# A change to a kernel

A Trainium2 kernel in raw Bass. Each change is traced through the code before it is run; then its result is given, and at the end why.

## The inputs

The reference program's inputs, by name, type and shape:

~~~text
x: float32 [16, 112, 112, 96]
L0_conv_qkv_w: float32 [96, 288]
L0_conv_qkv_b: float32 [288]
L0_conv_proj_w: float32 [96, 96]
L0_conv_proj_b: float32 [96]
L0_conv_rel_bias: float32 [169, 3]
L0_conv_ln1_g: float32 [96]
L0_conv_ln1_b: float32 [96]
L0_conv_ln2_g: float32 [96]
L0_conv_ln2_b: float32 [96]
L0_conv_fc1_w: float32 [96, 384]
L0_conv_fc1_b: float32 [384]
L0_conv_fc2_w: float32 [384, 96]
L0_conv_fc2_b: float32 [96]
L1_conv_dw_kernel: float32 [3, 3, 1, 96]
L1_conv_dw_bias: float32 [96]
L1_conv_pw_kernel: float32 [1, 1, 96, 96]
L1_conv_pw_bias: float32 [96]
L1_conv_gamma: float32 [96]
L1_conv_beta: float32 [96]
L1_conv_moving_mean: float32 [96]
L1_conv_moving_var: float32 [96]
~~~

## The kernel

This version passes the check below. Parts that the changes do not touch are left out, as marked.

~~~python
from contextlib import ExitStack
import numpy as np
import concourse.bass as bass
from concourse import mybir
ALU = mybir.AluOpType
ACT = mybir.ActivationFunctionType
F32 = mybir.dt.float32
AX_X = mybir.AxisListType.X
WS, SHIFT = 7, 3
NT = WS * WS
HW, C, HEADS = 112, 96, 3
HD = C // HEADS
NWIN = HW // WS
TOK = WS * HW
PT_ = WS * NWIN
HALF = TOK // 2
HID = 4 * C
MC = HID // 128
PAIRS = NWIN // 2
GROUPS = [(0, 3), (3, 3), (6, 2)]
HEAD_ORDER = ((0, 1, 2), (2, 0, 1))
HALVES = ((0, 4), (4, 3))
SCALE = float(HD) ** -0.5
LN_EPS, BN_EPS = 1e-4, 1e-3
MASKED = -100.0
MAP_W = HW + 2
AREA = 10
AREAS = 5
TOP_ROWS, LOW_ROWS = 5, 2
LOOP_FIRST = 6
KEYS = 4 * 16
UNROLL = 4
def swin_conv_kernel(nc, x, qkv_w, qkv_b, proj_w, proj_b, rel_bias_rt, ln1_g, ln1_b, ln2_g, ln2_b,
                     fc1_w, fc1_b, fc2_w, fc2_b, dw_kernel, dw_bias, pw_kernel, pw_bias, gamma, beta,
                     moving_mean, moving_var, eye, rolled_eye, mask, head_blocks, out):
    B = x.shape[0]
    NS = B * NWIN
    LOOPS = (NS - 3 - LOOP_FIRST) // UNROLL
    x_chunks = x.rearrange("b h (c j) f -> (b h c) (j f)", j=WS)
    out_rows = out.rearrange("b h w f -> (b h) w f")
    def nth(strip, tiles, tile):
        if isinstance(strip, int) and strip > NS - 1:
            return tiles * NS
        return tiles * strip + tile + 1
    def wait(eng, sem, count):
        if isinstance(count, int) and count <= 0:
            return
        eng.wait_ge(sem, count)
    def has(strip):
        return not isinstance(strip, int) or 0 <= strip < NS
    def start(value, most):
        if isinstance(value, int):
            return value
        return nc.s_assert_within(value, 0, most,
                                  skip_runtime_bounds_check_because="it follows from the strip's number")
    def steps(eng, step, first=-2):
        for t in range(first, LOOP_FIRST):
            step(t, t % UNROLL)
        with eng.Fori(0, LOOPS) as it:
            for u in range(UNROLL):
                step(it * UNROLL + (LOOP_FIRST + u), (LOOP_FIRST + u) % UNROLL)
        for t in range(LOOP_FIRST + UNROLL * LOOPS, NS + 4):
            step(t, t % UNROLL)
    def is_zero(value, period):
        return 1 - (value + period - 1) // period
    def area_of_strip(s):
        k = s % NWIN
        own = k % 2 + (k + 1) // NWIN + is_zero(s % (2 * NWIN), 2 * NWIN) * 3 \
            + is_zero((s + NWIN) % (2 * NWIN), 2 * NWIN) * 4
        return own * AREA
    def area_below_strip(s):
        k = (s + 1) % NWIN
        below = k % 2 + (k + 1) // NWIN + is_zero((s + 1) % (2 * NWIN), 2 * NWIN) * 4 \
            + is_zero((s + 1 + NWIN) % (2 * NWIN), 2 * NWIN) * 3
        return below * AREA
    with ExitStack() as ctx:
        def sb(name, *shape):
            return ctx.enter_context(nc.sbuf_tensor(name, list(shape), F32))
        def sem(name):
            return ctx.enter_context(nc.semaphore(name))
# ... lines 81 to 88 left out
        wpw = sb("wpw", C + 1, C)
# ... lines 90 to 94 left out
        x_in = sb("x_in", PT_, 4, WS, C)
        xn = sb("xn", PT_, WS, C)
        x1 = sb("x1", PT_, WS, C)
        x1n = sb("x1n", PT_, WS, C)
# ... lines 99 to 103 left out
        prob = sb("prob", 128, PAIRS * HEADS, 64)
        vbd = sb("vbd", 128, 2, NWIN * C + HD)
        probT = sb("probT", 128, 4, 3, 128)
        attnT = sb("attnT", C + 1, NT, NWIN)
        x1T = sb("x1T", C, TOK)
        hT = sb("hT", 128, MC, TOK)
        acc = sb("acc", C + 1, WS, HW)
        ymap = sb("ymap", C, AREAS * AREA, MAP_W)
        smax = sb("smax", 128, PAIRS * HEADS)
        ssum = sb("ssum", 128, PAIRS * HEADS)
        srec = sb("srec", 128, PAIRS * HEADS)
        ln = [{name: sb(f"{name}{i}", PT_, *shape) for name, shape in
               (("stats", (WS, 6)), ("sum", (WS,)), ("diff", (WS,)), ("dev", (WS,)), ("between", (WS,)),
                ("within", (WS,)), ("minus_mean", (WS,)), ("var_eps", (WS,)), ("rstd", (WS,)),
                ("offset", (WS,)))} for i in (1, 2)]
        bank = [ctx.enter_context(nc.psum_tensor(f"bank{i}", [128, 512], F32)) for i in range(8)]
# ... lines 120 to 125 left out
        xt_psum, q_psum, k_psum, v_psum = sem("xt_psum"), sem("q_psum"), sem("k_psum"), sem("v_psum")
        s_psum, pt_psum, o_psum, proj_psum = sem("s_psum"), sem("pt_psum"), sem("o_psum"), sem("proj_psum")
        x1t_psum, h_psum, y_psum, yt_psum = sem("x1t_psum"), sem("h_psum"), sem("y_psum"), sem("yt_psum")
        pw_psum = sem("pw_psum")
        xt_ready, q_ready, k_copied, exp_done = sem("xt_ready"), sem("q_ready"), sem("k_copied"), sem("exp_done")
        pt_ready, o_ready, x1t_ready = sem("pt_ready"), sem("o_ready"), sem("x1t_ready")
        h_ready, ymap_ready, out_ready = sem("h_ready"), sem("ymap_ready"), sem("out_ready")
        xn_ready, x1n_ready = sem("xn_ready"), sem("x1n_ready")
        s_biased, max_ready, sum_done, rec_ready = sem("s_biased"), sem("max_ready"), sem("sum_done"), sem("rec_ready")
        v_ready, y_ready, x1_ready = sem("v_ready"), sem("y_ready"), sem("x1_ready")
        stats_done = [sem("stats1_done"), sem("stats2_done")]
        parts_done = [sem("parts1_done"), sem("parts2_done")]
        halves_done = [sem("halves1_done"), sem("halves2_done")]
        ln_ready = [sem("ln1_ready"), sem("ln2_ready")]
        top_done, low_done = sem("top_done"), sem("low_done")
        shifted, p_ready = sem("shifted"), sem("p_ready")
        rstd_done = [sem("rstd1_done"), sem("rstd2_done")]
        scale_ready = [sem("scale1_ready"), sem("scale2_ready")]
        bias0 = hT[:, 0, 0:HEADS * NT]
        maskt = hT[:, 1, 0:4 * NT].rearrange("p (a b m) -> p a b m", a=2, b=2)
        pw_raw = hT[0:C, 2, 0:C]
        qkv_raw = hT[0:C, 2, C:4 * C]
        proj_row = hT[0:1, 2, 4 * C:5 * C]
        w1_raw = x1T[:, 0:HID]
        rows = x1[0:1].rearrange("p j f -> p (j f)")
# ... lines 151 to 156 left out
        def _(sp):
# ... lines 158 to 167 left out
            for dst, src in const:
                sp.dma_start(dst, src).then_inc(const_loaded, 16)
            for dst, src in ((proj_b_row, proj_b), (pw_b_row, pw_bias), (gamma_row, gamma), (beta_row, beta),
                             (mean_row, moving_mean), (var_row, moving_var)):
                sp.dma_start(dst, src.rearrange("(u f) -> u f", u=1)).then_inc(rows_loaded, 16)
            def load(t, phase):
                s = t + 3
                if not has(s):
                    return
                slot = (phase + 3) % UNROLL
                wait(sp, x1_ready, nth(t - 1, 2, 1))
                image, k = s // NWIN, s % NWIN
                first = (image * HW + k * WS + SHIFT) * NWIN
# ... lines 181 to 185 left out
            def spread_keys(t):
                if not has(t + 1):
                    return
                wait(sp, s_psum, nth(t, 3, 2))
                wait(sp, k_copied, nth(t + 1, 2, 1))
                for h, part in ((0, 1), (1, 2), (2, 0), (2, 3)):
                    hp = slice(h * HD, (h + 1) * HD)
                    sp.dma_start(kbd[hp, part, :], kT[hp, :]).then_inc(k_ready, 16)
            def store(t, phase):
                i = t - 4
                if not has(i):
                    return
                slot = phase % 2
                wait(sp, out_ready, nth(i, 2, 1))
                image, k = i // NWIN, (i + 1) % NWIN
                top = image * HW + k * WS + 2
                low = image * HW + (k + 1) % NWIN * WS
                for row, at, n in ((top, 0, TOP_ROWS), (low, TOP_ROWS, LOW_ROWS)):
                    sp.dma_start(out_rows[bass.ds(start(row, B * HW - n), n)].rearrange("r w f -> w r f"),
                                 o_tile[:, slot, at:at + n]).then_inc(out_stored[slot], 16)
            def step(t, phase):
                load(t, phase)
                spread_keys(t)
                store(t, phase)
# ... lines 210 to 229 left out
        def _(pe):
# ... lines 231 to 244 left out
            def scores(t):
                if not has(t):
                    return
                wait(pe, q_ready, nth(t, 2, 1))
                wait(pe, k_ready, KEYS * nth(t, 1, 0))
                for g, (first, n) in enumerate(GROUPS):
                    if g == 0:
                        wait(pe, xt_ready, nth(t + 1, 2, 1))
                    elif g == 1:
                        wait(pe, y_ready, nth(t - 2, 2, 1))
                    else:
                        wait(pe, ymap_ready, nth(t - 2, 2, 1))
                    for p in range(n):
                        for side in range(2):
                            w = 2 * (first + p) + side
                            mm = pe.matmul(bank[g][64 * side:64 * side + 64, p * HEADS * NT:(p + 1) * HEADS * NT],
                                           qT[:, w * NT:w * NT + 64],
                                           kbd[:, 1 - (first + p) % 2:4 - (first + p) % 2, w * NT:(w + 1) * NT],
                                           start=True, stop=True)
                    mm.then_inc(s_psum, 1)
            def queries_keys(t):
                if not has(t + 1):
                    return
                wait(pe, xt_ready, nth(t + 1, 2, 1))
                for u in range(2):
                    if u == 0:
                        wait(pe, pt_ready, nth(t - 1, 4, 1))
                    else:
                        wait(pe, ymap_ready, nth(t - 2, 2, 0))
                    pe.matmul(bank[3 + u][0:C, 0:HALF], wqkv[:, 0:C], xT[:, 8 * u:8 * u + 8, 0, 0:NT],
                              start=True, stop=True).then_inc(q_psum, 1)
                for u in range(2):
                    if u == 0:
                        wait(pe, x1_ready, nth(t - 1, 2, 0))
                    else:
                        wait(pe, o_ready, nth(t - 1, 2, 1))
                    pe.matmul(bank[5 + u][0:C, 0:HALF], wqkv[:, C:2 * C], xT[:, 8 * u:8 * u + 8, 0, 0:NT],
                              start=True, stop=True).then_inc(k_psum, 1)
            def values(t):
                if not has(t + 1):
                    return
                for i in range(4):
                    if i < 2:
                        wait(pe, s_biased, nth(t, 3, i + 1))
                    else:
                        wait(pe, q_ready, nth(t + 1, 2, i - 2))
                    for j in range(4):
                        w = 4 * i + j
                        mm = pe.matmul(bank[1 + i][:, j * C:(j + 1) * C], xT[:, w], wqkv[:, 2 * C:3 * C],
                                       start=True, stop=True)
                    mm.then_inc(v_psum, 1)
            def turn_x1(t):
                if not has(t - 1):
                    return
                wait(pe, x1n_ready, nth(t - 1, 1, 0))
                for i, (js, b) in enumerate(((range(0, 4), 7), (range(4, 7), 0))):
                    if i == 0:
                        wait(pe, x1_ready, nth(t - 1, 2, 1))
                        wait(pe, out_ready, nth(t - 4, 2, 0))
                    else:
                        wait(pe, s_biased, nth(t, 3, 0))
                        wait(pe, out_ready, nth(t - 4, 2, 1))
                    for a, j in enumerate(js):
                        mm = pe.transpose(bank[b][0:C, a * PT_:(a + 1) * PT_], x1n[:, j, :], ident[0:PT_, 0:PT_])
                    mm.then_inc(x1t_psum, 1)
            def mlp(t):
                if not has(t - 1):
                    return
                for i in range(2 * MC):
                    half, m = i // MC, i % MC
                    first, n = ((0, 4), (4, 3))[half]
                    if m == 0:
                        wait(pe, x1t_ready, nth(t - 1, 2, half))
                    if i < 2:
                        wait(pe, k_copied, nth(t + 1, 2, i))
                    elif i == 2:
                        wait(pe, x1t_ready, nth(t - 1, 2, 0))
                    else:
                        wait(pe, h_ready, nth(t - 1, 6, i - 3))
                    pe.matmul(bank[5 + i % 3][:, 0:n * PT_], w1[:, m * 128:(m + 1) * 128],
                              x1T[:, first * PT_:(first + n) * PT_], start=True, stop=True).then_inc(h_psum, 1)
                for half, (first, n) in enumerate(((0, 4), (4, 3))):
                    wait(pe, h_ready, nth(t - 1, 6, 3 * half + 2))
                    if half == 0:
                        wait(pe, x1t_ready, nth(t - 1, 2, 1))
                    else:
                        wait(pe, v_ready, nth(t + 1, 4, 0))
                    for a in range(n):
                        j = first + a
                        for m in range(MC):
                            mm = pe.matmul(bank[half][0:PT_, a * C:(a + 1) * C], hT[:, m, j * PT_:(j + 1) * PT_],
                                           w2[:, m, :], start=(m == 0), stop=(m == MC - 1))
                    mm.then_inc(y_psum, 1)
            def turn_probs(t, d):
                wait(pe, p_ready, nth(t, 3, (2 * d + 1) // 3))
                if d < 3:
                    wait(pe, v_ready, nth(t + 1, 4, d + 1))
                else:
                    wait(pe, pt_ready, nth(t, 4, 0))
                b = bank[(2, 3, 4, 2)[d]]
                for i, slot in enumerate((0, 4, 2)):
                    mm = pe.transpose(b[:, i * 128:(i + 1) * 128], prob[:, 6 * d + slot:6 * d + slot + 2, :], ident[:])
                mm.then_inc(pt_psum, 1)
            def weigh_values(t, phase, d):
                if d == 0:
                    wait(pe, v_ready, nth(t, 4, 3))
                    wait(pe, h_ready, nth(t - 1, 6, 3))
                if d == 2:
# ... lines 353 to 363 left out
                if d % 2:
                    mm.then_inc(o_psum, 1)
            def attend(t, phase):
                if not has(t):
                    return
                turn_probs(t, 0)
                turn_probs(t, 1)
                turn_probs(t, 2)
                weigh_values(t, phase, 0)
                turn_probs(t, 3)
                for d in range(1, 4):
                    weigh_values(t, phase, d)
            def turn_x(t):
                if not has(t + 2):
                    return
                wait(pe, xn_ready, nth(t + 2, 1, 0))
                for i, (js, perm, b) in enumerate(((range(3, 7), ident[0:PT_, 0:PT_], 7),
                                                   (range(0, 3), roll[:], 0))):
                    if i == 0:
                        wait(pe, h_ready, nth(t - 1, 6, 5))
                    else:
                        wait(pe, y_ready, nth(t - 1, 2, 0))
                    for a, j in enumerate(js):
                        mm = pe.transpose(bank[b][0:C, a * PT_:(a + 1) * PT_], xn[:, j, :], perm)
                    mm.then_inc(xt_psum, 1)
            def pointwise(t):
                if not has(t - 4):
                    return
                wait(pe, top_done, nth(t - 4, 9, 8))
                wait(pe, low_done, nth(t - 4, 9, 8))
                for i, ((first, n), b) in enumerate(zip(HALVES, (7, 0))):
                    if i == 0:
                        wait(pe, x1_ready, nth(t - 1, 2, 1))
                    else:
                        wait(pe, s_biased, nth(t, 3, 0))
                    wait(pe, out_ready, nth(t - 5, 2, i))
                    for a in range(n):
                        mm = pe.matmul(bank[b][0:HW, a * C:(a + 1) * C], acc[:, first + a, :], wpw[:],
                                       start=True, stop=True)
                    mm.then_inc(pw_psum, 1)
            def turn_y(t):
                if not has(t - 1):
                    return
                for i, (first, n, b) in enumerate(((0, 4, 4), (4, 3, 2))):
                    wait(pe, y_ready, nth(t - 1, 2, i))
                    wait(pe, pt_ready, nth(t, 4, i + 2))
                    for a in range(n):
                        mm = pe.transpose(bank[b][0:C, a * PT_:(a + 1) * PT_], x1[:, first + a, :],
                                          ident[0:PT_, 0:PT_])
                    mm.then_inc(yt_psum, 1)
            def project(t):
                if not has(t):
                    return
                wait(pe, o_ready, nth(t, 2, 1))
                for i, (first, n, b) in enumerate(((0, 4, 5), (4, 3, 7))):
                    if i == 1:
                        wait(pe, xt_ready, nth(t + 2, 2, 0))
                    for a in range(n):
                        j = first + a
                        col = j - SHIFT if j >= SHIFT else j - SHIFT + WS
                        mm = pe.matmul(bank[b][0:PT_, a * C:(a + 1) * C],
                                       attnT[:, col * WS:(col + 1) * WS, :], wproj[:],
                                       start=True, stop=True)
                    mm.then_inc(proj_psum, 1)
            def step(t, phase):
                scores(t)
                queries_keys(t)
                pointwise(t)
                values(t)
                turn_x1(t)
                mlp(t)
                attend(t, phase)
                turn_x(t)
                turn_y(t)
                project(t)
            steps(pe, step)
        @block.scalar
        def _(act):
            act.wait_ge(dve_set, 14)
            act.wait_ge(pool_cleared, 2)
            def exps(t, g):
                if not has(t):
                    return
                first, n = GROUPS[g]
                wait(act, shifted, nth(t, 3, g))
                p = prob[:, HEADS * first:HEADS * (first + n), 0:NT]
                act.activation(p, p, ACT.Exp).then_inc(exp_done, 1)
            def queries_keys(t):
                if not has(t + 1):
                    return
                wait(act, s_psum, nth(t, 3, 2))
                for u in range(2):
                    wait(act, q_psum, nth(t + 1, 2, u))
                    act.activation(qT[:, u * HALF:(u + 1) * HALF], bank[3 + u][0:C, 0:HALF], ACT.Identity,
                                   bias=bqkv[:, 0:1], scale=SCALE).then_inc(q_ready, 1)
                wait(act, k_ready, KEYS * nth(t, 1, 0))
                for u in range(2):
                    wait(act, k_psum, nth(t + 1, 2, u))
                    act.activation(kT[:, u * HALF:(u + 1) * HALF], bank[5 + u][0:C, 0:HALF], ACT.Identity,
                                   bias=bqkv[:, 1:2]).then_inc(k_copied, 1)
            def outputs(t, phase):
                if not has(t - 4):
                    return
                slot = phase % 2
                wait(act, out_stored[slot], 32 * ((t - 4) // 2))
                for i, ((first, n), b) in enumerate(zip(HALVES, (7, 0))):
                    wait(act, pw_psum, nth(t - 4, 2, i))
                    act.copy(o_tile[:, slot, first:first + n],
                             bank[b][0:HW, 0:n * C].rearrange("p (r f) -> p r f", r=n)).then_inc(out_ready, 1)
            def normalise(which, s, dst, src, ready):
                b = ln[which]
                wait(act, scale_ready[which], nth(s, 1, 0))
                for j in range(WS):
                    last = act.activation(dst[:, j], src[:, j], ACT.Identity, bias=b["offset"][:, j:j + 1],
                                          scale=b["rstd"][:, j:j + 1])
                last.then_inc(ready, 1)
            def x1_turned(t):
                if not has(t - 1):
                    return
                wait(act, h_psum, nth(t - 2, 6, 5))
                for i, (first, n, b) in enumerate(((0, 4, 7), (4, 3, 0))):
                    wait(act, x1t_psum, nth(t - 1, 2, i))
                    act.copy(x1T[:, first * PT_:(first + n) * PT_], bank[b][0:C, 0:n * PT_]).then_inc(x1t_ready, 1)
            def gelus(t):
                if not has(t - 1):
                    return
                wait(act, y_psum, nth(t - 2, 2, 1))
                for i in range(2 * MC):
                    half, m = i // MC, i % MC
                    first, n = ((0, 4), (4, 3))[half]
                    wait(act, h_psum, nth(t - 1, 6, i))
                    act.activation(hT[:, m, first * PT_:(first + n) * PT_], bank[5 + i % 3][:, 0:n * PT_],
                                   ACT.Gelu_apprx_tanh, bias=bfc1[:, m:m + 1]).then_inc(h_ready, 1)
            def probs_turned(t):
                if not has(t):
                    return
                wait(act, o_psum, nth(t - 1, 2, 1))
                for d in range(4):
                    wait(act, pt_psum, nth(t, 4, d))
                    act.copy(probT[:, d].rearrange("p i n -> p (i n)"), bank[(2, 3, 4, 2)[d]][:, 0:384])\
                        .then_inc(pt_ready, 1)
            def attention_out(t):
# ... lines 506 to 509 left out
                for u in range(2):
# ... lines 511 to 516 left out
                    if u == 1:
                        last = act.copy(dst[:, 0, far:], src[:, 7, far:])
                    last.then_inc(o_ready, 1)
            def x_turned(t):
                if not has(t + 2):
                    return
                wait(act, v_psum, nth(t + 1, 4, 3))
                for i, (first, n, b) in enumerate(((0, 4, 7), (4, 3, 0))):
                    wait(act, xt_psum, nth(t + 2, 2, i))
                    src = bank[b][0:C, 0:n * PT_].rearrange("p (n w) -> p n w", w=NWIN)
                    src = src.unsqueeze(1).broadcast_to([C, 2, n * WS, NWIN])
                    dst = xT[:].rearrange("p w d n -> p d n w")[:, :, first * WS:(first + n) * WS, :]
                    act.copy(dst, src).then_inc(xt_ready, 1)
            def into_map(t, phase):
                if not has(t - 1):
# ... lines 532 to 541 left out
                for i, ((first, n), b) in enumerate(zip(HALVES, (4, 2))):
                    wait(act, yt_psum, nth(s, 2, i))
                    src = bank[b][0:C, 0:n * PT_].rearrange("p (j r c) -> p j r c", j=n, r=WS)
                    for r0, nr, row in parts:
                        dst = ymap[:, bass.ds(start(row, AREAS * AREA - nr), nr), 1:1 + HW].rearrange("p r (c j) -> p j r c", j=WS)
                        last = act.activation(dst[:, first:first + n], src[:, :, r0:r0 + nr, :], ACT.Relu,
                                              bias=cols[:, 4:5])
                    last.then_inc(ymap_ready, 1)
            def step(t, phase):
                queries_keys(t)
                outputs(t, phase)
                if has(t - 1):
                    wait(act, x1t_psum, nth(t - 2, 2, 1))
                    normalise(1, t - 1, x1n, x1, x1n_ready)
                exps(t, 0)
                exps(t, 1)
                x1_turned(t)
                exps(t, 2)
                gelus(t)
                if has(t + 2):
                    wait(act, xt_psum, nth(t + 1, 2, 1))
                    normalise(0, t + 2, xn, x_in[:, (phase + 2) % UNROLL], xn_ready)
                probs_turned(t)
                attention_out(t)
                x_turned(t)
                into_map(t, phase)
            steps(act, step)
        @block.vector
        def _(dve):
# ... lines 571 to 575 left out
            dve.wait_ge(pe_set, 1)
            dve.tensor_tensor(bfc1[:], bank[1][:, 0:MC], bfc1[:], ALU.add).then_inc(dve_set, 1)
            dve.tensor_tensor(bqkv[:], bank[0][0:C, 0:3], bqkv[:], ALU.add).then_inc(dve_set, 1)
            dve.wait_ge(dve_set, 3)
            dve.tensor_scalar(bqkv[:, 0:1], bqkv[:, 0:1], SCALE, None, ALU.mult).then_inc(dve_set, 1)
            dve.tensor_scalar(wqkv[:], qkv_raw, cols[:, 0:1], None, ALU.mult).then_inc(dve_set, 1)
            dve.wait_ge(pe_set, 2)
            dve.tensor_tensor(proj_row, bank[3][0:1, 0:C], proj_b_row, ALU.add).then_inc(dve_set, 1)
            dve.tensor_scalar(w1[:], w1_raw, cols[:, 2:3], None, ALU.mult).then_inc(dve_set, 1)
            dve.tensor_scalar(var_eps, var_row, BN_EPS, None, ALU.add).then_inc(dve_set, 1)
            dve.wait_ge(pool_set, 1)
            dve.tensor_tensor(inv_row, std_row, gamma_row, ALU.mult).then_inc(dve_set, 1)
            dve.tensor_tensor(row_a, bank[2][0:1, 0:C], pw_b_row, ALU.add).then_inc(dve_set, 1)
            dve.wait_ge(dve_set, 10)
            dve.tensor_tensor(row_b, row_a, mean_row, ALU.subtract).then_inc(dve_set, 1)
            dve.wait_ge(dve_set, 11)
            dve.tensor_tensor(row_a, row_b, inv_row, ALU.mult).then_inc(row_step := sem("row_step"), 1)
            dve.wait_ge(row_step, 1)
            dve.tensor_tensor(pw_row, row_a, beta_row, ALU.add).then_inc(dve_set, 1)
            dve.wait_ge(pe_set, 3)
            dve.tensor_tensor(wpw[0:C], bank[4][0:C, 0:C], pw_raw, ALU.mult).then_inc(dve_set, 1)
            dve.wait_ge(bias_doubled, 16)
            for last_strip in range(2):
                for p in range(PAIRS):
                    m = maskt[:, last_strip, p // (PAIRS - 1)]
                    for i, h in enumerate(HEAD_ORDER[p % 2]):
                        last = dve.tensor_tensor(table[:, last_strip, HEADS * p + i], bias0[:, h * NT:(h + 1) * NT],
                                                 m, ALU.add)
            last.then_inc(dve_set, 1)
            dve.wait_ge(dve_set, 14)
            dve.wait_ge(pool_cleared, 2)
            dve.wait_ge(row_moved, 32)
            def add_bias(t, phase, g):
                if not has(t):
                    return
                first, n = GROUPS[g]
                if g == 0:
                    wait(dve, pt_psum, nth(t - 1, 4, 3))
                wait(dve, s_psum, nth(t, 3, g))
                which = (t % NWIN + 1) // NWIN if phase == UNROLL - 1 else 0
                bias = (table[:, which] if isinstance(which, int) else table[:, bass.ds(start(which, 1), 1)].squeeze(1))
                dst = prob[:, HEADS * first:HEADS * (first + n), 0:NT]
                dve.tensor_tensor(dst,
                                  bank[g][:, 0:n * HEADS * NT].rearrange("p (a m) -> p a m", m=NT),
                                  bias[:, HEADS * first:HEADS * (first + n)],
                                  ALU.add).then_inc(s_biased, 1)
            def find_max(t, g):
                if not has(t):
                    return
                first, n = GROUPS[g]
                at = slice(HEADS * first, HEADS * (first + n))
                wait(dve, s_biased, nth(t, 3, g))
                dve.tensor_reduce(smax[:, at], prob[:, at, 0:NT], AX_X, ALU.max).then_inc(max_ready, 1)
            def add_up(t, g):
                if not has(t):
                    return
                first, n = GROUPS[g]
                at = slice(HEADS * first, HEADS * (first + n))
                wait(dve, exp_done, nth(t, 3, g))
                p = prob[:, HEADS * first:HEADS * (first + n), 0:NT]
                dve.tensor_reduce(ssum[:, at], p, AX_X, ALU.add).then_inc(sum_done, 1)
                wait(dve, sum_done, nth(t, 3, g))
                dve.reciprocal(srec[:, at], ssum[:, at]).then_inc(rec_ready, 1)
            def tap(t, i):
                c = t - 3
                if not has(c):
                    return
                dy, dx = i // 3 - 1, i % 3
                top = area_below_strip(c) + 1 + dy
                low = top + TOP_ROWS + ((c + 1) % NWIN + 1) // NWIN
                if i == 0:
                    wait(dve, ymap_ready, nth(c + 1, 2, 1))
                    wait(dve, pw_psum, nth(t - 4, 2, 1))
                for row, at, n, done in ((top, 0, TOP_ROWS, top_done), (low, TOP_ROWS, LOW_ROWS, low_done)):
                    src = ymap[:, bass.ds(start(row, AREAS * AREA - n), n), dx:dx + HW]
                    dst = acc[0:C, at:at + n, :]
                    if i == 0:
                        dve.tensor_scalar(dst, src, taps[:, 0:1], None, ALU.mult).then_inc(done, 1)
                    else:
                        wait(dve, done, nth(c, 9, i - 1))
                        dve.scalar_tensor_tensor(out=dst, in0=src, scalar=taps[:, i:i + 1], in1=dst,
                                                 op0=ALU.mult, op1=ALU.add).then_inc(done, 1)
            def values(t, phase, i):
                if not has(t + 1):
                    return
                wait(dve, o_psum, nth(t - 1, 2, 1))
                wait(dve, v_psum, nth(t + 1, 4, i))
                dst = vbd[:, (phase + 1) % 2, 4 * i * C:4 * (i + 1) * C].rearrange("p (w f) -> p w f", w=4)
                dve.tensor_tensor(dst, bank[1 + i][:, 0:4 * C].rearrange("p (w f) -> p w f", w=4), heads[:],
                                  ALU.mult).then_inc(v_ready, 1)
            def norm_stats(which, s, src, eps):
                b = ln[which]
                for j in range(WS):
                    last = dve.bn_stats(b["stats"][:, j], src[:, j])
                last.then_inc(stats_done[which], 1)
                st = b["stats"]
                wait(dve, stats_done[which], nth(s, 1, 0))
                dve.tensor_tensor(b["sum"][:], st[:, :, 1], st[:, :, 4], ALU.add)
                dve.tensor_tensor(b["diff"][:], st[:, :, 1], st[:, :, 4], ALU.subtract)
                dve.tensor_tensor(b["dev"][:], st[:, :, 2], st[:, :, 5], ALU.add).then_inc(parts_done[which], 1)
                wait(dve, parts_done[which], nth(s, 1, 0))
                dve.tensor_scalar(b["minus_mean"][:], b["sum"][:], -0.5, None, ALU.mult)
                dve.scalar_tensor_tensor(out=b["between"][:], in0=b["diff"][:], scalar=0.25, in1=b["diff"][:],
                                         op0=ALU.mult, op1=ALU.mult)
                dve.tensor_scalar(b["within"][:], b["dev"][:], 1.0 / C, eps, ALU.mult, ALU.add)\
                    .then_inc(halves_done[which], 1)
                wait(dve, halves_done[which], nth(s, 1, 0))
                dve.tensor_tensor(b["var_eps"][:], b["between"][:], b["within"][:], ALU.add)\
                    .then_inc(ln_ready[which], 1)
            def norm_x(t, phase):
                if not has(t + 2):
                    return
                slot = (phase + 2) % UNROLL
                wait(dve, xn_ready, nth(t + 1, 1, 0))
                wait(dve, x_loaded[slot], 32 * ((t + 2) // UNROLL + 1))
                norm_stats(0, t + 2, x_in[:, slot], LN_EPS)
            def add_x1(t):
                if not has(t - 1):
                    return
                wait(dve, x1n_ready, nth(t - 1, 1, 0))
                wait(dve, x1_ready, nth(t - 1, 2, 1))
                for i, (first, n) in enumerate(((0, 4), (4, 3))):
                    wait(dve, y_psum, nth(t - 1, 2, i))
                    js = slice(first, first + n)
                    dve.tensor_tensor(x1[:, js], bank[i][0:PT_, 0:n * C].rearrange("p (j f) -> p j f", j=n),
                                      x1[:, js], ALU.add).then_inc(y_ready, 1)
            def add_x(t, phase):
                if not has(t):
                    return
                wait(dve, yt_psum, nth(t - 1, 2, 1))
                for i, (first, n, b) in enumerate(((0, 4, 5), (4, 3, 7))):
                    wait(dve, proj_psum, nth(t, 2, i))
                    js = slice(first, first + n)
                    dve.tensor_tensor(x1[:, js], bank[b][0:PT_, 0:n * C].rearrange("p (j f) -> p j f", j=n),
                                      x_in[:, phase, js], ALU.add).then_inc(x1_ready, 1)
                wait(dve, x1_ready, nth(t, 2, 1))
                norm_stats(1, t, x1, LN_EPS)
            def step(t, phase):
                for g in range(3):
                    add_bias(t, phase, g)
                for g in range(3):
                    find_max(t, g)
                tap(t, 0)
                tap(t, 1)
                values(t, phase, 0)
                values(t, phase, 1)
                add_up(t, 0)
                add_up(t, 1)
                values(t, phase, 2)
                values(t, phase, 3)
                add_up(t, 2)
                norm_x(t, phase)
                tap(t, 2)
                tap(t, 3)
                add_x1(t)
                for i in range(4, 9):
                    tap(t, i)
                add_x(t, phase)
            steps(dve, step)
        @block.gpsimd
        def _(pool):
            pool.memset(bias0, 0.0).then_inc(pool_cleared, 1)
            pool.memset(mh_row, -0.5)
            pool.memset(minus_half[:], -0.5)
# ... lines 740 to 743 left out
            pool.memset(qT[:, TOK:], 0.0)
            pool.memset(ymap[:], 0.0).then_inc(pool_cleared, 1)
            pool.wait_ge(pool_cleared, 2)
            pool.wait_ge(dve_set, 8)
            pool.tensor_tensor(std_row, var_eps, mh_row, ALU.pow).then_inc(pool_set, 1)
            def shift(t, g):
                if not has(t):
                    return
                first, n = GROUPS[g]
                wait(pool, max_ready, nth(t, 3, g))
                p = prob[:, HEADS * first:HEADS * (first + n), 0:NT]
                m = smax[:, HEADS * first:HEADS * (first + n)].unsqueeze(2).broadcast_to([128, HEADS * n, NT])
                pool.tensor_tensor(p, p, m, ALU.subtract).then_inc(shifted, 1)
            def divide(t, g):
                if not has(t):
                    return
                first, n = GROUPS[g]
                wait(pool, rec_ready, nth(t, 3, g))
                p = prob[:, HEADS * first:HEADS * (first + n), 0:NT]
                r = srec[:, HEADS * first:HEADS * (first + n)].unsqueeze(2).broadcast_to([128, HEADS * n, NT])
                pool.tensor_tensor(p, p, r, ALU.mult).then_inc(p_ready, 1)
            def root(which, s):
                b = ln[which]
                wait(pool, ln_ready[which], nth(s, 1, 0))
                pool.tensor_tensor(b["rstd"][:], b["var_eps"][:], minus_half[0:PT_], ALU.pow)\
                    .then_inc(rstd_done[which], 1)
                wait(pool, rstd_done[which], nth(s, 1, 0))
                pool.tensor_tensor(b["offset"][:], b["minus_mean"][:], b["rstd"][:], ALU.mult)\
                    .then_inc(scale_ready[which], 1)
            def step(t, phase):
                if has(t - 1):
                    root(1, t - 1)
                shift(t, 0)
                shift(t, 1)
                shift(t, 2)
                for g in range(3):
                    divide(t, g)
                if has(t + 2):
                    root(0, t + 2)
            steps(pool, step)
_F = "float32"
_BLOCK = "L0_conv_"
_CONV = "L1_conv_"
_INS = ([_BLOCK + n for n in ("qkv_w", "qkv_b", "proj_w", "proj_b", "rel_bias", "ln1_g", "ln1_b", "ln2_g", "ln2_b",
                              "fc1_w", "fc1_b", "fc2_w", "fc2_b")]
# ... lines 789 to 813 left out
def kernel(**inputs):
# ... lines 815 to 818 left out
    def give(name, a):
        a = np.ascontiguousarray(a)
        arrays[name] = a
        args.append(nc.dram_tensor(name, a.shape, mybir.dt.from_np(a.dtype), kind="ExternalInput").ap())
# ... lines 823 to 838 left out
    args.append(nc.dram_tensor("out_0", shape, F32, kind="ExternalOutput").ap())
# ... lines 840 to 843 left out
~~~

## The check

Each version is built for the chip and then run in the instruction-level simulator with its race detector on. The run must end, and the outputs must be finite and agree with the reference within bounds. A version can fail by a data race, a semaphore race, a deadlock, NaN or inf, wrong values, a read of memory that it has not written, or a refusal by the build. The simulator fills memory that was never written with NaN and refuses most reads of bytes that still belong to an earlier tile. The race detector takes semaphore waits and drains, with what follows from them, as order. Queue order serves between TensorE's matmuls and transposes, except in the row-tile case below; on another engine it does not order a compute instruction's write after an earlier compute instruction's read, whatever the distance. It also counts as data races, when nothing orders them, two engines on one PSUM bank and 32-partition quadrant, reads included; two matmuls from different row tiles of one tiling mode into one bank and quadrant; and two Pool instructions in which different Q7 cores both read or both write the same 16 partitions, the cores being counted from each operand's start partition. A wait on an engine's compute instruction covers its earlier compute instructions. Most reads of SBUF or PSUM bytes last written under another tensor's name are refused, padding included.

## Change 1, to the kernel above

~~~diff
--- before.py
+++ after.py
@@ -27,6 +27,7 @@
 AREA = 10
 AREAS = 5
 TOP_ROWS, LOW_ROWS = 5, 2
+ACT_NORM = 4
 LOOP_FIRST = 6
 KEYS = 4 * 16
 UNROLL = 4
@@ -107,7 +108,7 @@
         attnT = sb("attnT", C + 1, NT, NWIN)
         x1T = sb("x1T", C, TOK)
         hT = sb("hT", 128, MC, TOK)
-        acc = sb("acc", C + 1, WS, HW)
+        acc = sb("acc", C + 1, 2, WS, HW)
         ymap = sb("ymap", C, AREAS * AREA, MAP_W)
         smax = sb("smax", 128, PAIRS * HEADS)
         ssum = sb("ssum", 128, PAIRS * HEADS)
@@ -141,6 +142,7 @@
         shifted, p_ready = sem("shifted"), sem("p_ready")
         rstd_done = [sem("rstd1_done"), sem("rstd2_done")]
         scale_ready = [sem("scale1_ready"), sem("scale2_ready")]
+        xn_rest, x1n_rest = sem("xn_rest"), sem("x1n_rest")
         bias0 = hT[:, 0, 0:HEADS * NT]
         maskt = hT[:, 1, 0:4 * NT].rearrange("p (a b m) -> p a b m", a=2, b=2)
         pw_raw = hT[0:C, 2, 0:C]
@@ -271,6 +273,7 @@
                         wait(pe, pt_ready, nth(t - 1, 4, 1))
                     else:
                         wait(pe, ymap_ready, nth(t - 2, 2, 0))
+                        wait(pe, v_ready, nth(t, 4, 3))
                     pe.matmul(bank[3 + u][0:C, 0:HALF], wqkv[:, 0:C], xT[:, 8 * u:8 * u + 8, 0, 0:NT],
                               start=True, stop=True).then_inc(q_psum, 1)
                 for u in range(2):
@@ -280,10 +283,10 @@
                         wait(pe, o_ready, nth(t - 1, 2, 1))
                     pe.matmul(bank[5 + u][0:C, 0:HALF], wqkv[:, C:2 * C], xT[:, 8 * u:8 * u + 8, 0, 0:NT],
                               start=True, stop=True).then_inc(k_psum, 1)
-            def values(t):
+            def values(t, tiles):
                 if not has(t + 1):
                     return
-                for i in range(4):
+                for i in tiles:
                     if i < 2:
                         wait(pe, s_biased, nth(t, 3, i + 1))
                     else:
@@ -297,21 +300,20 @@
                 if not has(t - 1):
                     return
                 wait(pe, x1n_ready, nth(t - 1, 1, 0))
+                wait(pe, x1n_rest, nth(t - 1, 1, 0))
                 for i, (js, b) in enumerate(((range(0, 4), 7), (range(4, 7), 0))):
                     if i == 0:
                         wait(pe, x1_ready, nth(t - 1, 2, 1))
-                        wait(pe, out_ready, nth(t - 4, 2, 0))
                     else:
                         wait(pe, s_biased, nth(t, 3, 0))
-                        wait(pe, out_ready, nth(t - 4, 2, 1))
                     for a, j in enumerate(js):
                         mm = pe.transpose(bank[b][0:C, a * PT_:(a + 1) * PT_], x1n[:, j, :], ident[0:PT_, 0:PT_])
                     mm.then_inc(x1t_psum, 1)
-            def mlp(t):
+            def hidden(t, half):
                 if not has(t - 1):
                     return
-                for i in range(2 * MC):
-                    half, m = i // MC, i % MC
+                for i in range(MC * half, MC * (half + 1)):
+                    m = i % MC
                     first, n = ((0, 4), (4, 3))[half]
                     if m == 0:
                         wait(pe, x1t_ready, nth(t - 1, 2, half))
@@ -323,8 +325,12 @@
                         wait(pe, h_ready, nth(t - 1, 6, i - 3))
                     pe.matmul(bank[5 + i % 3][:, 0:n * PT_], w1[:, m * 128:(m + 1) * 128],
                               x1T[:, first * PT_:(first + n) * PT_], start=True, stop=True).then_inc(h_psum, 1)
+            def second_layer(t):
+                if not has(t - 1):
+                    return
                 for half, (first, n) in enumerate(((0, 4), (4, 3))):
                     wait(pe, h_ready, nth(t - 1, 6, 3 * half + 2))
+                    wait(pe, out_ready, nth(t - 4, 2, half))
                     if half == 0:
                         wait(pe, x1t_ready, nth(t - 1, 2, 1))
                     else:
@@ -377,6 +383,7 @@
                 if not has(t + 2):
                     return
                 wait(pe, xn_ready, nth(t + 2, 1, 0))
+                wait(pe, xn_rest, nth(t + 2, 1, 0))
                 for i, (js, perm, b) in enumerate(((range(3, 7), ident[0:PT_, 0:PT_], 7),
                                                    (range(0, 3), roll[:], 0))):
                     if i == 0:
@@ -386,19 +393,19 @@
                     for a, j in enumerate(js):
                         mm = pe.transpose(bank[b][0:C, a * PT_:(a + 1) * PT_], xn[:, j, :], perm)
                     mm.then_inc(xt_psum, 1)
-            def pointwise(t):
+            def pointwise(t, phase):
                 if not has(t - 4):
                     return
                 wait(pe, top_done, nth(t - 4, 9, 8))
                 wait(pe, low_done, nth(t - 4, 9, 8))
-                for i, ((first, n), b) in enumerate(zip(HALVES, (7, 0))):
+                for i, ((first, n), b) in enumerate(zip(HALVES, (0, 1))):
                     if i == 0:
-                        wait(pe, x1_ready, nth(t - 1, 2, 1))
-                    else:
-                        wait(pe, s_biased, nth(t, 3, 0))
+                        wait(pe, x1t_ready, nth(t - 1, 2, 1))
+                    else:
+                        wait(pe, v_ready, nth(t + 1, 4, 0))
                     wait(pe, out_ready, nth(t - 5, 2, i))
                     for a in range(n):
-                        mm = pe.matmul(bank[b][0:HW, a * C:(a + 1) * C], acc[:, first + a, :], wpw[:],
+                        mm = pe.matmul(bank[b][0:HW, a * C:(a + 1) * C], acc[:, phase % 2, first + a, :], wpw[:],
                                        start=True, stop=True)
                     mm.then_inc(pw_psum, 1)
             def turn_y(t):
@@ -428,10 +435,14 @@
             def step(t, phase):
                 scores(t)
                 queries_keys(t)
-                pointwise(t)
-                values(t)
+                values(t, (0, 1))
                 turn_x1(t)
-                mlp(t)
+                values(t, (2,))
+                hidden(t, 0)
+                values(t, (3,))
+                pointwise(t, phase)
+                hidden(t, 1)
+                second_layer(t)
                 attend(t, phase)
                 turn_x(t)
                 turn_y(t)
@@ -448,7 +459,7 @@
                 wait(act, shifted, nth(t, 3, g))
                 p = prob[:, HEADS * first:HEADS * (first + n), 0:NT]
                 act.activation(p, p, ACT.Exp).then_inc(exp_done, 1)
-            def queries_keys(t):
+            def queries(t):
                 if not has(t + 1):
                     return
                 wait(act, s_psum, nth(t, 3, 2))
@@ -456,6 +467,9 @@
                     wait(act, q_psum, nth(t + 1, 2, u))
                     act.activation(qT[:, u * HALF:(u + 1) * HALF], bank[3 + u][0:C, 0:HALF], ACT.Identity,
                                    bias=bqkv[:, 0:1], scale=SCALE).then_inc(q_ready, 1)
+            def keys(t):
+                if not has(t + 1):
+                    return
                 wait(act, k_ready, KEYS * nth(t, 1, 0))
                 for u in range(2):
                     wait(act, k_psum, nth(t + 1, 2, u))
@@ -466,14 +480,14 @@
                     return
                 slot = phase % 2
                 wait(act, out_stored[slot], 32 * ((t - 4) // 2))
-                for i, ((first, n), b) in enumerate(zip(HALVES, (7, 0))):
+                for i, ((first, n), b) in enumerate(zip(HALVES, (0, 1))):
                     wait(act, pw_psum, nth(t - 4, 2, i))
                     act.copy(o_tile[:, slot, first:first + n],
                              bank[b][0:HW, 0:n * C].rearrange("p (r f) -> p r f", r=n)).then_inc(out_ready, 1)
             def normalise(which, s, dst, src, ready):
                 b = ln[which]
                 wait(act, scale_ready[which], nth(s, 1, 0))
-                for j in range(WS):
+                for j in range(ACT_NORM):
                     last = act.activation(dst[:, j], src[:, j], ACT.Identity, bias=b["offset"][:, j:j + 1],
                                           scale=b["rstd"][:, j:j + 1])
                 last.then_inc(ready, 1)
@@ -484,12 +498,12 @@
                 for i, (first, n, b) in enumerate(((0, 4, 7), (4, 3, 0))):
                     wait(act, x1t_psum, nth(t - 1, 2, i))
                     act.copy(x1T[:, first * PT_:(first + n) * PT_], bank[b][0:C, 0:n * PT_]).then_inc(x1t_ready, 1)
-            def gelus(t):
+            def gelus(t, half):
                 if not has(t - 1):
                     return
                 wait(act, y_psum, nth(t - 2, 2, 1))
-                for i in range(2 * MC):
-                    half, m = i // MC, i % MC
+                for i in range(MC * half, MC * (half + 1)):
+                    m = i % MC
                     first, n = ((0, 4), (4, 3))[half]
                     wait(act, h_psum, nth(t - 1, 6, i))
                     act.activation(hT[:, m, first * PT_:(first + n) * PT_], bank[5 + i % 3][:, 0:n * PT_],
@@ -548,16 +562,17 @@
                                               bias=cols[:, 4:5])
                     last.then_inc(ymap_ready, 1)
             def step(t, phase):
-                queries_keys(t)
-                outputs(t, phase)
+                queries(t)
                 if has(t - 1):
                     wait(act, x1t_psum, nth(t - 2, 2, 1))
                     normalise(1, t - 1, x1n, x1, x1n_ready)
-                exps(t, 0)
-                exps(t, 1)
+                keys(t)
                 x1_turned(t)
-                exps(t, 2)
-                gelus(t)
+                for g in range(3):
+                    exps(t, g)
+                gelus(t, 0)
+                outputs(t, phase)
+                gelus(t, 1)
                 if has(t + 2):
                     wait(act, xt_psum, nth(t + 1, 2, 1))
                     normalise(0, t + 2, xn, x_in[:, (phase + 2) % UNROLL], xn_ready)
@@ -636,7 +651,7 @@
                 dve.tensor_reduce(ssum[:, at], p, AX_X, ALU.add).then_inc(sum_done, 1)
                 wait(dve, sum_done, nth(t, 3, g))
                 dve.reciprocal(srec[:, at], ssum[:, at]).then_inc(rec_ready, 1)
-            def tap(t, i):
+            def tap(t, phase, i):
                 c = t - 3
                 if not has(c):
                     return
@@ -645,10 +660,10 @@
                 low = top + TOP_ROWS + ((c + 1) % NWIN + 1) // NWIN
                 if i == 0:
                     wait(dve, ymap_ready, nth(c + 1, 2, 1))
-                    wait(dve, pw_psum, nth(t - 4, 2, 1))
+                    wait(dve, pw_psum, nth(t - 5, 2, 1))
                 for row, at, n, done in ((top, 0, TOP_ROWS, top_done), (low, TOP_ROWS, LOW_ROWS, low_done)):
                     src = ymap[:, bass.ds(start(row, AREAS * AREA - n), n), dx:dx + HW]
-                    dst = acc[0:C, at:at + n, :]
+                    dst = acc[0:C, (phase + 1) % 2, at:at + n, :]
                     if i == 0:
                         dve.tensor_scalar(dst, src, taps[:, 0:1], None, ALU.mult).then_inc(done, 1)
                     else:
@@ -687,12 +702,14 @@
                     return
                 slot = (phase + 2) % UNROLL
                 wait(dve, xn_ready, nth(t + 1, 1, 0))
+                wait(dve, xn_rest, nth(t + 1, 1, 0))
                 wait(dve, x_loaded[slot], 32 * ((t + 2) // UNROLL + 1))
                 norm_stats(0, t + 2, x_in[:, slot], LN_EPS)
             def add_x1(t):
                 if not has(t - 1):
                     return
                 wait(dve, x1n_ready, nth(t - 1, 1, 0))
+                wait(dve, x1n_rest, nth(t - 1, 1, 0))
                 wait(dve, x1_ready, nth(t - 1, 2, 1))
                 for i, (first, n) in enumerate(((0, 4), (4, 3))):
                     wait(dve, y_psum, nth(t - 1, 2, i))
@@ -715,21 +732,20 @@
                     add_bias(t, phase, g)
                 for g in range(3):
                     find_max(t, g)
-                tap(t, 0)
-                tap(t, 1)
+                tap(t, phase, 0)
                 values(t, phase, 0)
+                tap(t, phase, 1)
                 values(t, phase, 1)
-                add_up(t, 0)
-                add_up(t, 1)
+                tap(t, phase, 2)
                 values(t, phase, 2)
+                for g in range(3):
+                    add_up(t, g)
+                norm_x(t, phase)
                 values(t, phase, 3)
-                add_up(t, 2)
-                norm_x(t, phase)
-                tap(t, 2)
-                tap(t, 3)
+                tap(t, phase, 3)
                 add_x1(t)
                 for i in range(4, 9):
-                    tap(t, i)
+                    tap(t, phase, i)
                 add_x(t, phase)
             steps(dve, step)
         @block.gpsimd
@@ -762,7 +778,7 @@
                 p = prob[:, HEADS * first:HEADS * (first + n), 0:NT]
                 r = srec[:, HEADS * first:HEADS * (first + n)].unsqueeze(2).broadcast_to([128, HEADS * n, NT])
                 pool.tensor_tensor(p, p, r, ALU.mult).then_inc(p_ready, 1)
-            def root(which, s):
+            def root(which, s, dst, src, done):
                 b = ln[which]
                 wait(pool, ln_ready[which], nth(s, 1, 0))
                 pool.tensor_tensor(b["rstd"][:], b["var_eps"][:], minus_half[0:PT_], ALU.pow)\
@@ -770,16 +786,22 @@
                 wait(pool, rstd_done[which], nth(s, 1, 0))
                 pool.tensor_tensor(b["offset"][:], b["minus_mean"][:], b["rstd"][:], ALU.mult)\
                     .then_inc(scale_ready[which], 1)
+                for j in range(ACT_NORM, WS):
+                    last = pool.tensor_scalar(dst[:, j], src[:, j], b["minus_mean"][:, j:j + 1],
+                                              b["rstd"][:, j:j + 1], ALU.add, ALU.mult)
+                last.then_inc(done, 1)
             def step(t, phase):
                 if has(t - 1):
-                    root(1, t - 1)
+                    wait(pool, x1t_psum, nth(t - 2, 2, 1))
+                    root(1, t - 1, x1n, x1, x1n_rest)
                 shift(t, 0)
                 shift(t, 1)
                 shift(t, 2)
                 for g in range(3):
                     divide(t, g)
                 if has(t + 2):
-                    root(0, t + 2)
+                    wait(pool, xt_psum, nth(t + 1, 2, 1))
+                    root(0, t + 2, xn, x_in[:, (phase + 2) % UNROLL], xn_rest)
             steps(pool, step)
 _F = "float32"
 _BLOCK = "L0_conv_"
~~~

### Trace

1. The diff, hunk by hunk.
   - Constant `ACT_NORM = 4`.
   - `acc` becomes `[C+1, 2, WS, HW]`, which adds 7*112*4 = 3136 bytes per partition.
   - Semaphores `xn_rest` and `x1n_rest` are added.
   - PE `queries_keys` gains a `v_ready` wait before bank 4.
   - PE `values` takes a tile list.
   - `turn_x1` gains `x1n_rest` and loses both `out_ready` waits (banks 7, 0).
   - `mlp` splits into `hidden` (banks 5, 6, 7) and `second_layer` (banks 0, 1, with new `out_ready` waits).
   - `turn_x` gains `xn_rest`.
   - `pointwise` moves from banks 7, 0 to banks 0, 1, with new waits and an `acc` slot; the PE order changes.
   - ACT `queries_keys` splits, `normalise` does 4 of 7 columns, `outputs` reads banks 0, 1, `gelus` splits, and the step order changes.
   - DVE `tap` uses the `acc` slot and `pw_psum` of t-5; `norm_x` and `add_x1` gain waits; the step order changes.
   - Pool `root` also writes columns 4 to 6 of `xn` and `x1n`.

2. `acc` slots. `tap` at step t works on strip t-3 and writes slot `(phase + 1) % 2`. `pointwise` at step t reads strip t-4 from slot `phase % 2`. For t=7, tap handles strip 4 in slot 0; at t=8 pointwise reads strip 4 from slot 0. They agree. Reuse: tap 0 at t=9 (strip 6, slot 0) waits `pw_psum` of t-5 = 4, the last reader of slot 0. The setting of row C of `acc` is in left-out lines (constants), so it is not judged.

3. Pool columns. `pool.tensor_scalar(dst[:, j], src[:, j], minus_mean, rstd, ALU.add, ALU.mult)` computes (x - mean)*rstd, equal to ACT's rstd*x + offset. All operands are SBUF, 112 partitions from 0, so each Q7 core stays on its own partitions. `rstd` is covered by `rstd_done`; `minus_mean` precedes `var_eps`, whose `ln_ready` was waited on. Is `xn` overwritten too early? `wait(pool, xt_psum, nth(t + 1, 2, 1))` covers the earlier transposes, and `x1t_psum` of t-2 does so for `x1n`. Is `x1` changed under Pool? `add_x1` waits `x1n_rest`. Are `minus_mean` and `rstd` rewritten early? `norm_x` waits both `xn_ready` and `xn_rest` of t+1 before its statistics, and `add_x1` waits both x1n counts before `norm_stats(1, ...)`.

4. Could the new orders deadlock, in a middle step? PE `values` (0,1) needs `s_biased`, which DVE issues first. `turn_x1` needs ACT `normalise(1)` and Pool `root(1)`, both resting on step t-1's statistics. ACT `keys` needs `k_psum`, which needs `x1_ready` and `o_ready` of t-1. `hidden(t, 0)` needs `k_copied` and `x1t_ready`, both ahead of ACT's `exps`. `pointwise` needs `v_ready(t+1, 4, 0)`, which DVE gives after tap 0, whose waits lie in earlier steps. ACT `outputs` follows `gelus(t, 0)`, and `second_layer` needs its `out_ready` only after `hidden(t, 1)`. DVE `values` 3 needs `v_psum` 3, which PE issues before `pointwise`. No cycle appears among the printed lines.

5. Bank 0 in a middle step: scores g0, read by `add_bias`; `turn_x1` half 1 waits `s_biased(t,3,0)`; `x1_turned` reads; `pointwise` half 0 waits `x1t_ready(t-1,2,1)`; `outputs` reads; `second_layer` half 0 waits `out_ready(t-4,2,0)`; `turn_x` waits `y_ready(t-1,2,0)`. Each reader is waited for. At t = NS+1 there is no turn: does `pointwise` overtake step NS's `add_x1`? It waits `top_done(NS-3, 9, 8)`, tap 8 of DVE step NS, issued after `add_x1`, and a wait on an engine's compute instruction covers its earlier compute instructions.

6. Bank 7: `pointwise` has left it, so the removed `out_ready` wait in `turn_x1` half 0 has no reader to protect; `x1_ready(t-1,2,1)` still covers `add_x`. Bank 4: the added `v_ready(t,4,3)` belongs to step t-1, so it can be met.

7. Bank 1 in a middle step: scores g1 waits `y_ready(t-2,2,1)`; `add_bias` g1 reads; `values` tile 0 waits `s_biased(t,3,1)`; DVE `values` reads and gives `v_ready(t+1,4,0)`; `pointwise` half 1 waits on exactly that. `outputs` reads, then `second_layer` half 1 waits `out_ready(t-4,2,1)`. Ordered, but the protection of `add_bias` g1 from `pointwise` runs through the `values` tile.

8. Does that chain survive the last strips? Take B=1, NS=16: LOOPS = (16-3-6)//4 = 1, the loop covers t = 6..9, and t = 10..19 are plain integers. At t = NS-1 = 15, `scores(15)` runs and writes bank 1. PE `values(15, ...)` returns at `if not has(t + 1)`, as does DVE `values`. `pointwise(15)` runs, since strip 11 exists. Its wait `v_ready, nth(16, 4, 0)` falls into `return tiles * NS` = 64. Strip 15's four tiles brought `v_ready` to 64 during step 14, so this wait says nothing about step 15.

9. Does another wait order `add_bias(15, ·, 1)` before `pointwise(15)` half 1? PE waits since scores:
   - `queries_keys` returns.
   - `turn_x1` waits `x1n_ready`, `x1n_rest` and `x1_ready` of strip 14, made from step 14's DVE work, and `s_biased(15,3,0)` = 46. That is g0 only; g1 makes 47 and is later on DVE.
   - `hidden(15, 0)` waits `x1t_ready` of strip 14 and clamped `k_copied`.
   - `pointwise` waits `top_done` and `low_done` of strip 11 (step 14), `x1t_ready(14,2,1)`, and `out_ready` of strip 10 (step 14).

   ACT, before giving `x1t_ready`, has done `normalise(1, 14)` and `x1_turned`. `exps`, which would bring in g1 through `shifted`, now comes after `x1_turned`. Pool's `root(1, 14)` comes before its `shift`. So no path from g1's read reaches the write.

10. The accesses meet: DVE reads `bank[1][:, 0:n * HEADS * NT]`, 441 columns on 128 partitions; PE writes `bank[1][0:HW, ...]`, up to 288 columns from column 0 on partitions 0 to 111. Same bank, same quadrants, same bytes. The Trainium skill's PSUM page says that a TensorE write and a VectorE read on one bank and quadrant need a semaphore and raise a collision if they coincide. Before the change, half 1 sat in bank 0 behind `s_biased(t,3,0)`, which still holds when `values` is absent.

11. Weighing. Buffers, new normalisation columns and queue orders hold through all the middle strips. The one fault is at step NS-1: PE's `pointwise` half 1 writes bank 1 with no order against DVE's g1 bias add. It depends on no timing, because the missing order is in the waits themselves. The lucky timing in which DVE finishes first would leave values right, but the detector goes by waits. The forecast is a data race on PSUM bank 1 in the tail.

Verdict before the run: it fails with a data race (chance of passing: 6 in 100).

### Result

The version failed with a data race.

~~~text
PsumBankConflict: PSUM bank conflict (core 0): PE WRITE(bank1) and the earlier DVE READ(bank1) both use PSUM bank 1, partitions 0-31, and nothing orders them: the earlier instruction is DVE instruction #16858 and engine PE is only synchronized with DVE instructions through #16857.
Prior Instruction I-8266 : DVE TensorTensor wait:S[s_psum]>=767 out=[dt.float32@prob_set+576:[[1536, 128], [64, 9], [1, 49]]] in=[dt.float32@bank1_set:[[512, 128], [1, 441]], dt.float32@table_set+1617:[[2352, 128], [1, 441]]] op=AluOpType.add  update:S[s_biased]++1
Current Instruction I-3947 :  PE Matmult wait:S[out_ready]>=502 out=[dt.float32@bank1_set:[[512, 112], [1, 96]]] in=[dt.float32@wpw_set:[[96, 97], [1, 96]], dt.float32@acc_set+1232:[[1568, 97], [1, 112]]] start_tensor_calc=True stop_tensor_calc=True tile_size=(128, 128) tile_position=(0, 0) 
~~~

## Trying a fix

Step 9 found it. The message's `s_psum` 767 is `nth(255, 3, 1)`, so g1 of strip 255, `NS` 256; PE's `out_ready` 502 is `nth(250, 2, 1)`, half 1. Covered #16857 precedes unordered #16858. Half 1 needs `s_biased` 767 directly, since `values` vanishes there.

~~~diff
--- before.py
+++ after.py
@@ -404,4 +404,5 @@
                     else:
                         wait(pe, v_ready, nth(t + 1, 4, 0))
+                        wait(pe, s_biased, nth(t, 3, 1))
                     wait(pe, out_ready, nth(t - 5, 2, i))
                     for a in range(n):
~~~

At step 255 PE now waits for the g1 bias add before writing bank 1. In middle steps `values` tile 0 already required that count, and DVE gives it before its taps, so no cycle arises. Past step 255 the count clamps to 768, reached at step 255. Bank 0 and `second_layer` stay ordered in the tail. The remaining risk is a second fault in the last steps, or one resting on left-out lines such as the setting of `acc` row C. Chance of passing: 88 in 100.

The patched version passed the check.

The pass confirms that the bias add of g1 now comes before half 1's write, and that no second race or deadlock follows in the last steps. The patch cures the fault: the wait names the reader itself. Earlier steps already held that order through `values` tile 0, so only strip 255's step gains one, and no part of the change is given up. The patched version was not run on a chip.

## Why change 1 failed

The check's rule decides: two engines on one PSUM bank and quadrant must be ordered, reads included. Before the change, half 1 used bank 0 behind `s_biased(t, 3, 0)`, a count given by that bank's own reader, even in the last strip. By the Trainium skill's PSUM page, such a coincidence raises `PSUM_COLLISION` and can return wrong data. A chip is exposed, but whether the two accesses would coincide there was not run.

The trace in hindsight. The forecast was right, and by the right cause. Steps 8 and 9 decided it: the clamped `v_ready` count, then a search of PE's other waits that ended at g0 of `s_biased`. The strip numbers were worked for an assumed NS of 16. With the 256 of the run the argument carries over unchanged: LOOPS is 61, and t = 250 to 259 are plain integers. Step 7 had named the weak link, the chain through the `values` tile, and the result settles that doubt. Step 2 left row C of `acc` to unprinted lines; the patched version's pass shows no fault there.

To carry over. When PSUM work moves to another bank and its ordering relies on a wait for a neighbouring stage's next strip, check the last strip, where that stage returns early and the clamped count is already met, and find a wait that orders the bank's actual last reader before the new write, directly or through other waits.
